# A change to a kernel

A Trainium2 kernel in raw Bass. Each change is traced through the code before it is run; then its result is given, and at the end why.

## The inputs

From the reference program:

~~~python
kernel_name = 'mk_seq_preln_d1_jaxref_r2_2a0788'
~~~

The reference program's inputs, by name, type and shape:

~~~text
L0_attn_x: float32 [4, 2048, 512]
L0_attn_Wq: float32 [512, 1024]
L0_attn_Wk: float32 [512, 1024]
L0_attn_Wv: float32 [512, 1024]
L0_attn_Wo: float32 [1024, 512]
L0_attn_Wa: float32 [512, 16]
L0_attn_ba: float32 [16]
L0_ffn_CB: float32 [512, 512]
L0_ffn_SCB: float32 [512]
L0_ffn_bias: float32 [512]
~~~

## The kernel

This version passes the check below. Parts that the changes do not touch are left out, as marked.

~~~python
import concourse.bass as bass
from concourse import mybir
from contextlib import ExitStack
def gated_linear_attention_block(
    nc: bass.Bass,
    x: bass.AP,
    xT: bass.AP,
    Wq: bass.AP,
    Wk: bass.AP,
    Wv: bass.AP,
    Wo: bass.AP,
    Wa: bass.AP,
# ... lines 13 to 17 left out
):
# ... lines 19 to 22 left out
    B, N, DM = x.shape
    P = Wq.shape[1]
    H = Wa.shape[1]
    DH = P // H
    E = DH + 1
    C = 128
    L = C // 2
    NC = B * N // C
    CB_ = N // C
    KT = DM // 128
    PT = P // 128
    U = 512
# ... lines 35 to 39 left out
    GH = 4
    HH = 2 * GH
    GR = 32
# ... lines 43 to 50 left out
    SQ = 32
    x1_cols = nc.dram_tensor("x1_cols", [NC, C * DM], fp32).ap()
# ... lines 53 to 60 left out
    def row(eng, n):
        if isinstance(n, int):
            return n * C
        at = eng.snap(n * C)
        eng.compute_val(at)
        return at
    def exists(n):
        return not isinstance(n, int) or 0 <= n < NC
    def wait(eng, sem, value):
        if value is not None:
            eng.wait_ge(sem, value)
    def counts(eng, i, per, offsets):
        found = {}
        for d in offsets:
            if isinstance(i, int):
                found[d] = per * (i + d + 1) if i + d >= 0 else None
            else:
                found[d] = eng.snap(per * (i + d + 1))
                eng.compute_val(found[d])
        return found
# ... lines 81 to 88 left out
    with ExitStack() as ctx:
# ... lines 90 to 100 left out
        at_rows = [sb(f"at_rows{b}", [128, P]) for b in range(2)]
# ... lines 102 to 120 left out
        scale = eye8[:, :, :].rearrange("p h c -> p (h c)")
# ... lines 122 to 133 left out
        D = sb("D", [128, H, L])
        M = sb("M", [128, 2, HH, L])
        S = [sb(f"S{b}", [128, PT, E]) for b in range(2)]
# ... lines 137 to 139 left out
        num_sb = [sb(f"num_sb{r}", [128, 2, GH, E]) for r in range(2)]
# ... lines 141 to 148 left out
        raw = pieces(D, 2) + pieces(abc, 2) + pieces(kT, 2) + pieces(qs, 2) \
            + [k[:, U:2 * U]] + pieces(vw[:, HH:H, :], 1) + pieces(M, 2) \
            + pieces(at_rows[0], 2) + pieces(x_in[0], 1) + pieces(x_in[1], 1) \
            + pieces(at_rows[1], 2) + pieces(num_sb[0], 1) + pieces(num_sb[1], 1) \
            + pieces(qT[:, GH:PT, :], 2) + pieces(attn, 2)
        wo_hi, wo_lo = (w[:, 0:PT // KT, :, :].rearrange("p u k n -> p (u k) n") for w in (w_hi, w_lo))
        wf_hi, wf_lo = (w[:, PT // KT, :, :] for w in (w_hi, w_lo))
        oT_hi, oT_lo = ([w[:, 4 - b, 0:2, :].rearrange("p k (j c) -> p (k j) c", c=C) for b in range(2)]
                        for w in (w_hi, w_lo))
        fT_hi, fT_lo = ([w[:, 3, 2 + b, :].rearrange("p (j c) -> p j c", c=C) for b in range(2)] for w in (w_hi, w_lo))
        fT_in = [t.rearrange("p (j c) -> p j c", c=C) for t in pieces(kT, 2)]
        x1t = pieces(D, 2)
        x1 = [t[:, :] for t in relu_t]
# ... lines 162 to 168 stand in the diff
        stats2 = sb("stats2", [128, 6])
        moments2 = sb("moments2", [128, 2])
        vareps2 = sb("vareps2", [128, 1])
        rstd2 = sb("rstd2", [128, 1])
        G = [pb(f"G{b}") for b in range(2)]
        SC = pb("SC", 2)
        NUM = pb("NUM", 2)
        DS = pb("DS", 2)
        W = GH * E
        ZC = 512 - L
        TF = SC[:, :].rearrange("p (a x) -> p a x", a=2)[:, :, 0:KT * L]
        Y = [DS[:, 512:1024], DS[:, 0:512]]
        F = [NUM[:, 512:1024], NUM[:, 0:512]]
        num_banks = NUM[:, :].rearrange("p (a x) -> p a x", a=2)[:, :, 0:W].rearrange("p a (j d) -> p a j d", j=GH)
        sc4 = [SC[:, :].rearrange("p (e x) -> p e x", e=2)[:, :, GH * L * r:GH * L * (r + 1)]
# ... lines 184 to 187 left out
        scale_loaded = sem("scale_loaded")
        scaled = sem("scaled")
        wo_loaded = [sem(f"wo_loaded{u}") for u in range(PT // KT)]
        wf_loaded = sem("wf_loaded")
# ... lines 192 to 196 left out
        rows_loaded = sem("rows_loaded")
# ... lines 198 to 246 left out
        scores_ready = sem("scores_ready")
        M_ready = [sem(f"M_ready{r}") for r in range(2)]
# ... lines 249 to 260 left out
        oT_hi_ready = [sem(f"oT_hi_ready{h}") for h in range(2)]
        oT_lo_ready = [sem(f"oT_lo_ready{h}") for h in range(2)]
# ... lines 263 to 267 left out
        rstd2_ready = sem("rstd2_ready")
        x1n_ready = sem("x1n_ready")
        x1b_ready = sem("x1b_ready")
        x1t_ready = sem("x1t_ready")
        x1t_stored = sem("x1t_stored")
        fT_loaded = sem("fT_loaded")
        fT_ready = sem("fT_ready")
        fT_hi_ready = sem("fT_hi_ready")
        fT_lo_ready = sem("fT_lo_ready")
        F_ready = sem("F_ready")
        y_ready = sem("y_ready")
# ... lines 279 to 282 left out
        def tokens(s):
            return slice(C * s, C * s + C)
        def tiles_of(bank):
# ... lines 286 to 295 stand in the diff
            return t.rearrange("p j (a t) -> p a j t", a=2)
        def twos(r):
            return slice(GH * r, GH * (r + 1))
        def hs(r):
            return slice(HH * r, HH * (r + 1))
        @block.sync
        def _(sp):
# ... lines 303 to 315 left out
                        sp.wait_ge(xnT_ready[s], 1)
                        sp.dma_start(xt[s][:, :], x_rows[C * (2 + s):C * (2 + s) + C, :]).then_inc(x_loaded[s], 16)
            def output_weights(h):
# ... lines 319 to 328 stand in the diff
                sp.wait_ge(qs_ready[0], NC)
                sp.wait_ge(scores_ready, NC)
# ... lines 331 to 339 stand in the diff
            def store_rows(r, n, count):
                here = chunk_at(n)
                sp.wait_ge(attn_ready[r], count)
                for c in range(2):
                    for half in range(2):
                        q = 64 * c + SQ * half
                        sp.dma_start(cols_of(here)[c, r, :, :, SQ * half:SQ * half + SQ],
                                     attn[q:q + SQ, U * r:U * r + U].rearrange("f (b t) -> f b t", t=SQ))\
                            .then_inc(attn_stored[r], 16)
            def cols_of(n):
                return attn_cols[bass.ds(n, 1), :].rearrange("o (c r f b t) -> (o c) r f b t", c=2, r=2, f=SQ, t=L)
# ... lines 351 to 359 stand in the diff
                load_attn(n, b)
                load_x(n, b)
            def chunk_at(n):
                if isinstance(n, int):
                    return n
                at = sp.snap(n)
                sp.compute_val(at)
                return at
            def step(i, pair, b):
                one = counts(sp, i, 1, (-2, -1, 0))
                pairs = counts(sp, pair, 1, (-1, 0, 1))
                p16 = counts(sp, pair, 16, (0,))
                p80 = counts(sp, pair, 80, (1,))
                this_pair, next_pair = chunk_at(pair), chunk_at(pair + 1)
                this, coming = chunk_at(i), chunk_at(i + 1)
                def spread_decays(r, of_pair, c):
                    wait(sp, D_ready[r], one[0 - r])
                    for a in range(2):
                        at = GR * L * (2 * a + c) + HH * L * r
# ... lines 379 to 381 left out
                def products(r, n):
                    wait(sp, qs_ready[r], one[0 - r])
                    wait(sp, pc_ready, one[0])
                    for e in range(2):
                        sp.dma_start(pbc[64 * e:64 * e + 64, twos(r), :],
                                     product_rows[bass.ds(n, 1), HH * C * r:HH * C * (r + 1)]
                                     .rearrange("a (t e c) -> e a t c", e=2, c=C)[e]
                                     .broadcast_to([64, GH, C])).then_inc(pbc_loaded[r], 16)
# ... lines 390 to 400 left out
                def load_rows():
                    for s in range(2):
                        later = row(sp, i + 3 + s)
                        sp.wait_ge(stats_ready, pairs[1])
                        sp.dma_start(xt[s][:, :], x_rows[bass.ds(later, C), :]).then_inc(x_loaded[s], 16)
                def load_columns():
                    sp.wait_ge(xT_lo_ready[1], pairs[1])
                    sp.wait_ge(z_ready, pairs[1])
                    at = (pair + 2) * DM
                    if not isinstance(pair, int):
                        at = sp.snap(at)
# ... lines 412 to 417 left out
                def spread_norm():
                    sp.wait_ge(norm_stored, p16[0])
                    wait(sp, xT_normal, pairs[-1])
# ... lines 421 to 425 left out
                if b == 0 and exists(i):
                    wait(sp, num_ready[0], one[-1])
# ... lines 428 to 437 left out
                if isinstance(i, int) and i == NC:
                    sp.wait_ge(rows_loaded, 128)
                    for h in range(2):
                        sp.wait_ge(oT_lo_ready[h], 1)
# ... lines 442 to 457 left out
                    products(0, coming)
                if isinstance(i, int) and i == NC - 1:
                    sp.wait_ge(wo_lo_ready, KT + 2)
# ... lines 461 to 469 stand in the diff
                    for r in range(2):
                        sp.wait_ge(attn_stored[r], 64)
                    sp.wait_ge(wo_lo_ready, KT)
# ... lines 473 to 488 stand in the diff
                                     .rearrange("o (f b t) -> (o f) b t", f=SQ, t=C)[:, :, q:q + SQ],
# ... lines 490 to 516 stand in the diff
        @block.gpsimd
        def _(pool):
            pool.memset(ident[:, :], 0.0).then_inc(blank, 1)
            pool.memset(eye8[:, :, :], 0.0).then_inc(blank, 1)
# ... lines 521 to 528 left out
            for b in range(2):
                pool.memset(v1[b][:, :, DH:E], 1.0)
# ... lines 531 to 534 left out
            pool.affine_select(out=eye8[:, :, :], in_=eye8[:, :, :], compare_op=ALU.not_equal, fill=1.0,
                               base=0, pattern=[[0, HH], [-1, L]], channel_multiplier=1).then_inc(blank, 1)
            pool.wait_ge(blank, 4)
            pool.affine_select(out=eye8[:, :, :], in_=eye8[:, :, :], compare_op=ALU.not_equal, fill=1.0,
                               base=-L, pattern=[[0, HH], [-1, L]], channel_multiplier=1).then_inc(consts_ready, 1)
            def inverse_deviation(count):
                pool.wait_ge(vareps_ready, count)
                pool.tensor_tensor(moments[:, :, 1], vareps[:, :], minus_half[:, :], ALU.pow).then_inc(rstd_ready, 1)
            def inverse_deviation2(count):
                pool.wait_ge(vareps2_ready, count)
                pool.tensor_tensor(rstd2[:, :], vareps2[:, :], minus_half[:, 0:1], ALU.pow).then_inc(rstd2_ready, 1)
            def step(i, pair, b):
                if b == 0 and exists(i + 2):
                    pairs = counts(pool, pair, 1, (0, 1))
                    p16 = counts(pool, pair, 16, (0,))
# ... lines 550 to 553 left out
                    for kt in range(KT):
                        made = pool.tensor_tensor(x4[:, kt, :, :], x4[:, kt, :, :], norm_b[:, 0, :, :], ALU.subtract)
                    made.then_inc(xT_centred, 1)
                    pool.wait_ge(xT_centred, pairs[0])
                    for kt in range(KT):
# ... lines 559 to 565 stand in the diff
                    inverse_deviation2(1)
            def step2(i, _, b):
                if exists(i):
                    inverse_deviation2(counts(pool, i, 1, (0,))[0])
# ... lines 570 to 574 left out
        def _(act):
            def first_x_hi(s):
                act.wait_ge(xT_kept, s + 1)
                act.activation(xT_hi[:, :, tokens(s)], tiles_of(xT_bank(s)), ACT.Copy).then_inc(xT_hi_ready[s], 1)
            def x_hi(s):
                act.activation(xT_hi[:, :, tokens(s)], xT_in[:, :, tokens(s)], ACT.Copy).then_inc(xT_hi_ready[s], 1)
            def split_hi(n):
                act.wait_ge(raw_loaded[n], 16 * KT)
                for kt in range(KT):
                    act.activation(w_hi[:, order[n], kt, :], raw[KT * n + kt], ACT.Copy).then_inc(w_hi_ready, 1)
            first_x_hi(0)
            split_hi(0)
            first_x_hi(1)
# ... lines 588 to 594 stand in the diff
                for kt in range(KT):
                    act.wait_ge(wf_scaled, kt + 1)
                    act.activation(wf_hi[:, kt, :], raw_wf[kt], ACT.Copy).then_inc(wf_hi_ready, 1)
# ... lines 598 to 605 stand in the diff
                c32 = counts(act, i, 32, (0, 1))
                first, second = isinstance(i, int) and i == -1, isinstance(i, int) and i == 0
                G0, G1 = G
                def copy_kT():
                    act.wait_ge(kT_ready, one[0])
                    held = slice(0 if exists(i) else GH, PT if exists(i - 1) else GH)
                    for a in range(2):
                        act.activation(kT[:, held, stretch(a)], turned_k[a][:, held, :], ACT.Copy)\
                            .then_inc(kT_copied[a], 1)
                def copy_num(r):
                    act.wait_ge(num_ready[r], one[-1 - r])
                    wait(act, attn_ready[r], one[-2 - r])
                    act.activation(num_sb[r][:, :, :, :], num_banks, ACT.Copy).then_inc(num_copied[r], 1)
                def exp_logits():
# ... lines 620 to 622 left out
                    wait(act, one_exp_ready, pairs[0])
# ... lines 624 to 628 left out
                def k1_parts():
                    act.wait_ge(k_unit_ready[1], one[0])
                    wait(act, q_ready[3 if b == 1 else 0], pairs[0])
                    elu_parts(0, G0, exp_k_ready[1])
                def k0_parts():
                    act.wait_ge(k_unit_ready[0], one[1])
                    if b == 1:
                        wait(act, k_ready[0], one[0])
# ... lines 637 to 639 left out
                def q_parts(u):
                    act.wait_ge(q_unit_ready[u], pairs[1] if b == 1 else pairs[0])
                    if u == 0:
                        wait(act, k_ready[1], one[0])
# ... lines 644 to 657 left out
                def chunk_decay(n, counted, products0, products1):
# ... lines 659 to 663 left out
                    if exists(n):
                        act.wait_ge(pbc_loaded[1], products1)
                        wait(act, state_ready[1], counted[-1])
                    act.activation(pc[:, held, :], pbc[:, held, L - 1:C:L], ACT.Copy).then_inc(pc_ready, 1)
# ... lines 668 to 713 left out
                elif b == 1 and exists(i):
                    chunk_decay(i, one, None, c32[0])
                elif exists(i):
# ... lines 717 to 719 left out
                        output_weights_hi(1, range(KT, KT + 2))
                    k0_parts()
                    chunk_decay(i, one, c32[1], c32[0])
# ... lines 723 to 746 stand in the diff
            def x_stats(count16):
                for s in range(2):
                    dve.wait_ge(x_loaded[s], count16)
                    made = nc.vector.bn_stats(stats[:, s, :], xt[s][:, :])
                made.then_inc(stats_ready, 1)
            def x_moments(count):
# ... lines 753 to 755 left out
                dve.wait_ge(moments_ready, count)
                nc.vector.tensor_scalar(vareps[:, :], moments[:, :, 1], LN_EPS, None, ALU.add)\
                    .then_inc(vareps_ready, 1)
            def first_x_normal():
                dve.wait_ge(rstd_ready, 1)
                for s in range(2):
                    nc.vector.tensor_scalar(xt[s][:, :], xt[s][:, :], moments[:, s, 0:1], moments[:, s, 1:2],
                                            ALU.subtract, ALU.mult).then_inc(xn_ready, 1)
            def x_lo(s, count, whole):
                dve.wait_ge(xT_hi_ready[s], count)
                nc.vector.tensor_tensor(xT_lo[:, :, tokens(s)], whole, xT_hi[:, :, tokens(s)].bitcast(fp32),
                                        ALU.subtract).then_inc(xT_lo_ready[s], 1)
            def split_lo(n):
                for kt in range(KT):
                    dve.wait_ge(w_hi_ready, KT * n + kt + 1)
                    nc.vector.tensor_tensor(w_lo[:, order[n], kt, :], raw[KT * n + kt],
                                            w_hi[:, order[n], kt, :].bitcast(fp32), ALU.subtract).then_inc(w_lo_ready, 1)
# ... lines 773 to 785 left out
            nc.vector.tensor_scalar(wa[:, :, 0:H], wa_raw[:, :, :], 1.0, None, ALU.mult).then_inc(wa_ready, 1)
            for g in range(0, 128, GR):
                made = nc.vector.tensor_scalar(minus_ba[g:g + H, :], ba_c[g:g + H, :], -1.0, -SHIFT,
                                               ALU.mult, ALU.add)
            made.then_inc(ba_ready, 1)
            split_lo(1)
            def output_weights_lo(kts):
                for kt in kts:
                    dve.wait_ge(wo_hi_ready, kt + 1)
                    nc.vector.tensor_tensor(wo_lo[:, kt, :], raw_wo[kt], wo_hi[:, kt, :].bitcast(fp32),
                                            ALU.subtract).then_inc(wo_lo_ready, 1)
            def ffn_weights_lo():
                for kt in range(KT):
                    dve.wait_ge(wf_hi_ready, kt + 1)
# ... lines 800 to 810 stand in the diff
                nc.vector.tensor_tensor(x1[b], Y[b], x_in[b][:, :], ALU.add).then_inc(x1_ready, 1)
                dve.wait_ge(x1_ready, count)
                nc.vector.bn_stats(stats2[:, :], x1[b]).then_inc(stats2_ready, 1)
            def residual_deviation(count, biased=None):
                dve.wait_ge(stats2_ready, count)
                if biased is not None:
                    with_bias(biased)
                nc.vector.bn_aggr(moments2[:, :], stats2[:, :]).then_inc(moments2_ready, 1)
                dve.wait_ge(moments2_ready, count)
                nc.vector.tensor_scalar(vareps2[:, :], moments2[:, 1:2], LN_EPS, None, ALU.add)\
# ... lines 821 to 829 stand in the diff
                pairs = counts(dve, pair, 1, (-1, 0, 1, 2))
                x16 = counts(dve, pair, 16, (-1, 0, 1, 2))
                c32 = counts(dve, i, 32, (-1, 0, 1))
                a64 = counts(dve, i, 64, (-3, -2))
                p80 = counts(dve, pair, 80, (0,))
# ... lines 835 to 840 left out
                def elu_q(u, buffer):
                    dve.wait_ge(exp_q_ready[u], pairs[1] if b == 1 else pairs[0])
                    wait(dve, scores_ready, one[0])
                    wait(dve, qs_ready[u // 2], one[0] if b == 1 else one[-1])
# ... lines 845 to 847 left out
                def weighted_v(r, count, before, held):
                    dve.wait_ge(v_ready[r], count)
                    dve.wait_ge(D_ready[r], count)
                    wait(dve, delta_ready[r], before)
                    nc.vector.tensor_tensor(vw[:, hs(r), :], v1[held][:, hs(r), :],
                                            D[:, hs(r), L - 1:L].broadcast_to([128, HH, E]),
                                            ALU.mult).then_inc(vw_ready[r], 1)
# ... lines 855 to 858 left out
                def state(r):
                    dve.wait_ge(delta_ready[r], one[0 - r])
                    dve.wait_ge(pc_ready, one[0])
                    wait(dve, inter_ready[r], one[-1 - r])
                    if r == 0 and b == 1 and exists(i + 1):
                        dve.wait_ge(z_ready, pairs[1])
                    wait(dve, carry_ready[r], one[-1 - r])
# ... lines 866 to 870 left out
                    nc.vector.tensor_tensor(S_part[:, twos(r), :], S_mid[:, twos(r), :], spread_over(pc, r, 1),
                                            ALU.mult).then_inc(mid_scaled[r], 1)
# ... lines 873 to 875 left out
                def carried_on(r):
                    dve.wait_ge(pc_ready, one[1])
                    dve.wait_ge(state_ready[r], one[0 - r])
                    nc.vector.tensor_tensor(S_part[:, twos(r), :], S[o][:, twos(r), :], spread_over(pc, r, 0),
                                            ALU.mult).then_inc(carry_ready[r], 1)
                def masked(r):
                    dve.wait_ge(scores_ready, one[0])
                    dve.wait_ge(D_ready[r], one[0 - r])
                    wait(dve, num_ready[r], one[-1 - r])
                    nc.vector.tensor_tensor(m4[r], sc4[r], D[:, hs(r), :].rearrange("p (j e) c -> p e j c", e=2), ALU.mult)\
                        .then_inc(M_ready[r], 1)
                def scaled_q(r):
                    dve.wait_ge(pbc_loaded[r], c32[0 - r])
                    wait(dve, inter_ready[r], one[-1 - r])
                    for u in range(2 * r, 2 * r + 2):
                        dve.wait_ge(q_ready[u], pairs[-1] if r == 1 and b == 0 else pairs[0])
                    nc.vector.tensor_tensor(qs[:, twos(r), :], qT[:, twos(r), tokens(b ^ r)], pbc[:, twos(r), :],
                                            ALU.mult).then_inc(qs_ready[r], 1)
                def normalised(r):
                    h8 = hs(r)
                    dve.wait_ge(num_copied[r], one[-1 - r])
                    nc.vector.tensor_scalar(den[:, h8].rearrange("p (a j) -> p a j", a=2), num_sb[r][:, :, :, DH], DEN_EPS,
# ... lines 898 to 901 left out
                    nc.vector.tensor_tensor(num_sb[r][:, :, :, 0:DH], num_sb[r][:, :, :, 0:DH],
                                            rden[:, h8].rearrange("p (a j o) -> p a j o", a=2, o=1)
                                            .broadcast_to([128, 2, GH, DH]), ALU.mult).then_inc(num_normal[r], 1)
# ... lines 905 to 911 stand in the diff
                    wait(dve, exp_z_ready, pairs[0])
                    nc.vector.tensor_scalar(logits[:, :], DS[:, ZC:512], 1.0, None, ALU.mult).then_inc(logits_ready, 1)
                def decays():
                    dve.wait_ge(exp_z_ready, pairs[1])
                    nc.vector.tensor_scalar(one_exp[:, :], exp_z[:, :], 1.0, None, ALU.add).then_inc(one_exp_ready, 1)
                    wait(dve, decay_stored, p80[0])
# ... lines 918 to 920 left out
                    nc.vector.tensor_tensor_scan(pT[:, :], aT[:, :], zeros[:, :], keep[:, bass.ds(pair + 1, 1)],
                                                 ALU.mult, ALU.add).then_inc(pT_ready, 1)
                    dve.wait_ge(pT_ready, pairs[1])
                    nc.vector.memset(aT[:, 0:1], 0.0).then_inc(decay_ready, 1)
                def decay_matrix(r):
                    dve.wait_ge(abc_loaded[r], c32[1 - r])
                    wait(dve, M_ready[r], one[0 - r])
                    wait(dve, vw_ready[r], one[0 - r])
                    nc.vector.tensor_tensor_scan(
                        D[:, hs(r), :].rearrange("p h c -> p (h c)"), abc[:, HH * L * r:HH * L * (r + 1)],
                        eye8[:, :, :].rearrange("p h c -> p (h c)"), 0.0, ALU.mult, ALU.add).then_inc(D_ready[r], 1)
                gates = b == 1 and exists(i + 1)
                normal = b == 1 and exists(i + 3) and not first
# ... lines 934 to 958 left out
                    decays()
                for r in (1, 0):
                    if exists(i - r):
# ... lines 962 to 969 stand in the diff
                        x_lo(1, pairs[1], xT_in[:, :, tokens(1)])
                    if not second:
                        elu_k(1, 0)
# ... lines 973 to 982 left out
                if gates:
# ... lines 984 to 988 left out
                    if normal:
                        x_stats(x16[2])
                        dve.wait_ge(stats_ready, pairs[2])
                        dve.wait_ge(norm_stored, x16[0])
# ... lines 993 to 996 left out
                    if first:
                        split_lo(3)
                        x_stats(x16[2])
# ... lines 1000 to 1003 left out
                elif exists(i + 1):
# ... lines 1005 to 1009 left out
                    elu_k(0, 1)
                for r in (1, 0):
                    if exists(i - r) and exists(i + 1 - r):
# ... lines 1013 to 1018 stand in the diff
            def step2(i, _, b):
# ... lines 1020 to 1044 stand in the diff
                    if exists(i - 4):
                        wait(dve, y_stored, y16[-4])
                    nc.vector.tensor_tensor(y[1 - b], F[1 - b], x1b[1 - b], ALU.add).then_inc(y_ready, 1)
# ... lines 1048 to 1055 stand in the diff
                        dve.wait_ge(bias_loaded, 16)
                    residual_deviation(one[0], 1 - b)
                if isinstance(i, int) and i == 1:
                    ffn_weights_lo()
            steps(dve, step2, 1, NC + 3)
        @block.tensor
        def _(pe):
# ... lines 1063 to 1071 left out
            def halves_turned(to, j, rows):
                turned = []
                for a in range(2):
                    ps = slice(64 * a, 64 * a + 64)
                    turned.append(nc.tensor.transpose(to[a][:, L * j:L * j + L], rows[ps, 128 * j:128 * j + 128],
                                                      ident[ps, ps]))
                return turned
# ... lines 1079 to 1100 left out
            def step(i, pair, b):
# ... lines 1102 to 1130 left out
                def transposes():
                    count = due("k transposed", one[0])
                    for r in range(2):
                        if exists(i - 1 - r):
                            pe.wait_ge(M_ready[r], one[-1 - r])
                            pe.wait_ge(qs_ready[r], one[-1 - r])
                            pe.wait_ge(mid_ready[r], one[-1 - r])
                    if exists(i - 1):
# ... lines 1139 to 1141 left out
                        wait(pe, num_copied[0], one[-2])
# ... lines 1143 to 1147 left out
                    if exists(i):
                        pe.wait_ge(q_ready[0], pairs[0])
                        pe.wait_ge(k_ready[0], count)
# ... lines 1151 to 1159 left out
                def carried(r):
                    if not (exists(i) or exists(i - 1)):
                        pe.wait_ge(M_ready[r], one[-1 - r])
# ... lines 1163 to 1165 left out
                    if r == 0 and exists(i - 2):
                        count = due("carried", one[-2])
# ... lines 1168 to 1177 left out
                def within(r):
                    count = due(f"within{r}", one[-1 - r])
# ... lines 1180 to 1189 left out
                def delta(r):
                    if r == 0:
                        count = due("delta", one[0])
# ... lines 1193 to 1205 left out
                def scores():
                    count = due("scores", one[0])
# ... lines 1208 to 1212 left out
                    for r in (1, 0):
                        if exists(i - r):
                            for j in range(GH):
                                for e in range(2):
                                    for a in range(2):
                                        ps = slice(64 * e, 64 * e + 64)
                                        ts = slice(L * a, L * a + L)
                                        at = U * e + GH * L * r + L * j
# ... lines 1221 to 1224 left out
                    made.then_inc(scores_ready, 1)
# ... lines 1226 to 1250 left out
                def k0_unit():
                    if b == 1:
                        wait(pe, exp_k_ready[1], one[0])
# ... lines 1254 to 1292 left out
                if b == 1 and exists(i + 1):
# ... lines 1294 to 1296 left out
                    wait(pe, v_ready[1], one[0])
# ... lines 1298 to 1309 left out
                if isinstance(i, int) and i == NC:
                    for a in range(2):
                        pe.wait_ge(oT_lo_ready[a], 1)
# ... lines 1313 to 1316 left out
            steps(pe, step, -1, NC + 2, (PE_FIRST, PE_LAST))
            def step2(i, _, b):
                one = counts(pe, i, 1, (-4, -2, 0))
# ... lines 1320 to 1325 stand in the diff
                    wait(pe, x1_ready, one[-2])
# ... lines 1327 to 1337 stand in the diff
                    if exists(i - 4):
                        wait(pe, y_ready, one[-4])
                    else:
                        pe.wait_ge(num_copied[1], NC)
                    ffn_product(one[-2], b)
                if isinstance(i, int) and i == NC:
                    pe.wait_ge(y_ready, NC - 2)
# ... lines 1345 to 1365 left out
~~~

## The check

Each version is built for the chip and then run in the instruction-level simulator with its race detector on. The run must end, and the outputs must be finite and agree with the reference within bounds. A version can fail by a data race, a semaphore race, a deadlock, NaN or inf, wrong values, a read of memory that it has not written, or a refusal by the build. The simulator fills memory that was never written with NaN and refuses most reads of bytes that still belong to an earlier tile. The race detector takes semaphore waits and drains, with what follows from them, as order. Queue order serves between TensorE's matmuls and transposes, except in the row-tile case below; on another engine it does not order a compute instruction's write after an earlier compute instruction's read, whatever the distance. It also counts as data races, when nothing orders them, two engines on one PSUM bank and 32-partition quadrant, reads included; two matmuls from different row tiles of one tiling mode into one bank and quadrant; and two Pool instructions in which different Q7 cores both read or both write the same 16 partitions, the cores being counted from each operand's start partition. A wait on an engine's compute instruction covers its earlier compute instructions. Most reads of SBUF or PSUM bytes last written under another tensor's name are refused, padding included.

## Change 1, to the kernel above

~~~diff
--- before.py
+++ after.py
@@ -162,7 +162,7 @@
         x1b = [t[:, :] for t in exp_t]
         x1n = pieces(k, 2)
         y = [t[:, :] for t in xt]
-        at_cols = [t[:, :].rearrange("p (h a j t) -> p h a j t", h=2, a=2, t=L) for t in at_rows]
+        at_cols = [t[:, :].rearrange("p (r a j t) -> p r a j t", r=2, a=2, t=L) for t in at_rows]
         raw_wo = pieces(at_rows[0], 2) + pieces(x_in[0], 1) + pieces(x_in[1], 1) + pieces(at_rows[1], 2) \
             + pieces(xt[0], 1) + pieces(xt[1], 1)
         raw_wf = pieces(abc, 2) + pieces(qT[:, 0:GH, :], 2)
@@ -286,10 +286,10 @@
             return bank.rearrange("p (k c) -> p k c", c=C)
         def stretch(a):
             return slice(L * a, L * a + L)
-        def turned_in(b, h):
-            return at_cols[b][:, h, :, :, :].rearrange("p a j t -> p j a t")
-        def turned_out(t, h):
-            return t[:, GH * h:GH * h + GH, :].rearrange("p j (a t) -> p j a t", a=2)
+        def turned_in(b, r):
+            return at_cols[b][:, r, :, :, :].rearrange("p a j t -> p j a t")
+        def turned_out(t, r):
+            return t[:, GH * r:GH * r + GH, :].rearrange("p j (a t) -> p j a t", a=2)
         def both_of(banks):
             return banks.rearrange("p a (j t) -> p a j t", t=L)
         def by_stretch(t):
@@ -319,10 +319,7 @@
                 sp.wait_ge(w_lo_ready, NU * KT)
                 sp.wait_ge(stats_ready, NC // 2)
                 for kt in range(KT * h, KT * h + KT):
-                    for e in range(2):
-                        for r in range(2):
-                            to, at = SQ * (2 * e + r), DH * (HH * r + 2 * (kt - KT * h) + e) + SQ * h
-                            sp.dma_start(raw_wo[kt][to:to + SQ, :], Wo[at:at + SQ, :]).then_inc(wo_loaded[h], 16)
+                    sp.dma_start(raw_wo[kt], Wo[128 * kt:128 * kt + 128, :]).then_inc(wo_loaded[h], 16)
             def ffn_weights():
                 for r in range(2):
                     sp.wait_ge(D_ready[r], NC)
@@ -331,9 +328,7 @@
                 sp.dma_start(scale, SCB.rearrange("(a n) -> a n", a=1).broadcast_to([128, DM]))\
                     .then_inc(scale_loaded, 16)
                 for kt in range(KT):
-                    for x in range(4):
-                        at = 128 * x + SQ * kt
-                        sp.dma_start(raw_wf[kt][x:128:4, :], CBT[at:at + SQ, :]).then_inc(wf_loaded, 16)
+                    sp.dma_start(raw_wf[kt], CBT[128 * kt:128 * kt + 128, :]).then_inc(wf_loaded, 16)
                 sp.wait_ge(xT_normal, NC // 2 - 1)
                 sp.dma_start(bias_b[:, :], bias.rearrange("(a n) -> a n", a=1).broadcast_to([128, DM]))\
                     .then_inc(bias_loaded, 16)
@@ -351,9 +346,9 @@
             def load_attn(n, b):
                 for a in range(2):
                     for e in range(2):
-                        sp.dma_start(at_cols[b][64 * e:64 * e + 64, :, a, :, :].rearrange("p h j t -> p h (j t)"),
+                        sp.dma_start(at_cols[b][64 * e:64 * e + 64, :, a, :, :].rearrange("p r j t -> p r (j t)"),
                                      cols_of(n)[a ^ e, :, :, :, :]
-                                     .rearrange("r f (h a j) t -> a (r f) h (j t)", h=2, a=2)[a]).then_inc(rows_loaded, 16)
+                                     .rearrange("r f (h a j) t -> a (f h) r (j t)", h=2, a=2)[a]).then_inc(rows_loaded, 16)
             def load_x(n, b):
                 sp.dma_start(x_in[b][:, :], x_rows[bass.ds(row(sp, n), C), :]).then_inc(xin_loaded, 16)
             def load(n, b):
@@ -461,9 +456,10 @@
                     sp.wait_ge(rows_loaded, 64)
                     sp.wait_ge(xin_loaded, 16)
                     load(1, 1)
-                    ffn_weights()
                 if exists(i - 1):
                     store_rows(0, i - 1, one[-1])
+                if isinstance(i, int) and i == NC:
+                    ffn_weights()
                 if isinstance(i, int) and i == NC - 4:
                     output_weights(0)
                 if isinstance(i, int) and i == NC - 2:
@@ -473,16 +469,16 @@
                     load(0, 0)
             steps(sp, step, -1, NC + 2)
             def step2(i, _, b):
-                one = counts(sp, i, 1, (-3, -1, 0))
-                x16 = counts(sp, i, 16, (-2, 0))
-                r64 = counts(sp, i, 64, (-1, 1))
+                one = counts(sp, i, 1, (-3, -2, -1, 0))
+                x16 = counts(sp, i, 16, (-3, 0))
+                r64 = counts(sp, i, 64, (-2, 1))
                 y16 = counts(sp, i, 16, (-4,))
                 if isinstance(i, int) and i == 1:
                     for r in range(2):
                         sp.wait_ge(attn_stored[r], 64 * NC)
-                turning = exists(i - 1) and exists(i)
+                turning = exists(i - 2) and exists(i)
                 if turning:
-                    sp.wait_ge(x1t_ready, one[-1])
+                    sp.wait_ge(x1t_ready, one[-2])
                     for g in range(4):
                         q = SQ * g
                         sp.dma_start(x1_cols[bass.ds(chunk_at(i - 1), 1), :]
@@ -490,27 +486,26 @@
                                      x1t[1 - b][q:q + SQ, :].rearrange("f (b t) -> f b t", t=SQ)).then_inc(x1t_stored, 16)
                 if exists(i + 2):
                     sp.wait_ge(rows_loaded, r64[1])
-                    for h in range(2):
-                        sp.wait_ge(oT_lo_ready[h], one[0])
+                    for r in range(2):
+                        sp.wait_ge(oT_lo_ready[r], one[0])
                     load_attn(chunk_at(i + 2), b)
+                if turning:
+                    sp.wait_ge(x1t_stored, r64[-2])
+                    if isinstance(i, int) and i == 2:
+                        sp.wait_ge(scores_ready, NC + 1)
+                    if exists(i - 3):
+                        wait(sp, fT_loaded, x16[-3])
+                        wait(sp, fT_lo_ready, one[-3])
+                    sp.dma_start(fT_in[1 - b].rearrange("p j c -> p (j c)"),
+                                 x1_cols[bass.ds(chunk_at(i - 1), 1), :].rearrange("o (p c) -> (o p) c", p=128))\
+                        .then_inc(fT_loaded, 16)
                 if exists(i + 1):
                     sp.wait_ge(xin_loaded, x16[0])
                     sp.wait_ge(x1_ready, one[-1])
                     load_x(chunk_at(i + 1), 1 - b)
-                if turning:
-                    sp.wait_ge(x1t_stored, r64[-1])
-                    if isinstance(i, int) and i == 1:
-                        sp.wait_ge(scores_ready, NC + 1)
-                    if exists(i - 2):
-                        wait(sp, fT_loaded, x16[-2])
-                    if exists(i - 3):
-                        wait(sp, fT_lo_ready, one[-3])
-                    sp.dma_start(fT_in[1 - b].rearrange("p j c -> p (j c)"),
-                                 x1_cols[bass.ds(chunk_at(i - 1), 1), :].rearrange("o (p c) -> (o p) c", p=128))\
-                        .then_inc(fT_loaded, 16)
                 if exists(i - 3):
                     wait(sp, y_stored, y16[-4])
-                    wait(sp, y_ready, counts(sp, i, 1, (-3,))[-3])
+                    wait(sp, y_ready, one[-3])
                     sp.dma_start(out_rows[bass.ds(row(sp, i - 3), C), :], y[1 - b]).then_inc(y_stored, 16)
             steps(sp, step2, 1, NC + 3)
             sp.wait_ge(y_stored, 16 * NC)
@@ -559,7 +554,7 @@
                         made = pool.tensor_tensor(x4[:, kt, :, :], x4[:, kt, :, :], norm_b[:, 1, :, :], ALU.mult)
                     made.then_inc(xT_normal, 1)
                 if isinstance(i, int) and i == NC:
-                    pool.wait_ge(wf_loaded, 64 * KT)
+                    pool.wait_ge(wf_loaded, 16 * KT)
                     pool.wait_ge(scaled, 1)
                     for kt in range(KT):
                         pool.tensor_tensor(raw_wf[kt], raw_wf[kt], scale, ALU.mult).then_inc(wf_scaled, 1)
@@ -588,7 +583,7 @@
             split_hi(1)
             def output_weights_hi(h, kts):
                 act.wait_ge(q_unit_ready[2 * h + 1], NC // 2)
-                act.wait_ge(wo_loaded[h], 64 * KT)
+                act.wait_ge(wo_loaded[h], 16 * KT)
                 for kt in kts:
                     act.activation(wo_hi[:, kt, :], raw_wo[kt], ACT.Copy).then_inc(wo_hi_ready, 1)
             def ffn_weights_hi():
@@ -598,8 +593,8 @@
             def rows_hi(count64, product, b):
                 act.wait_ge(rows_loaded, count64)
                 wait(act, Y_ready, product)
-                for h in range(2):
-                    act.activation(turned_out(oT_hi[b], h), turned_in(b, h), ACT.Copy).then_inc(oT_hi_ready[h], 1)
+                for r in range(2):
+                    act.activation(turned_out(oT_hi[b], r), turned_in(b, r), ACT.Copy).then_inc(oT_hi_ready[r], 1)
             def step(i, pair, b):
                 one = counts(act, i, 1, (-3, -2, -1, 0, 1))
                 pairs = counts(act, pair, 1, (0, 1))
@@ -723,24 +718,28 @@
                     if closing:
                         output_weights_hi(1, range(KT + 2, PT))
                     copy_v(0)
-                if isinstance(i, int) and i == NC + 1:
-                    ffn_weights_hi()
             steps(act, step, -1, NC + 2)
             def step2(i, _, b):
                 one = counts(act, i, 1, (-4, -1))
-                x16 = counts(act, i, 16, (-2,))
+                x16 = counts(act, i, 16, (-3,))
                 r64 = counts(act, i, 64, (1,))
-                if exists(i - 2):
-                    act.wait_ge(fT_loaded, x16[-2])
+                def turned_hi(count, of):
+                    act.wait_ge(fT_ready, count)
+                    act.activation(by_stretch(fT_hi[of]), both_of(TF), ACT.Copy).then_inc(fT_hi_ready, 1)
+                if exists(i + 1):
+                    rows_hi(r64[1], one[-1], 1 - b)
+                if isinstance(i, int) and i == 1:
+                    ffn_weights_hi()
+                if isinstance(i, int) and i == 2:
+                    turned_hi(1, 0)
+                elif exists(i - 2):
+                    act.wait_ge(fT_loaded, x16[-3])
                     if exists(i - 4):
                         wait(act, F_ready, one[-4])
                     act.activation(fT_hi[b], fT_in[b], ACT.Copy).then_inc(fT_hi_ready, 1)
-                if exists(i + 1):
-                    rows_hi(r64[1], one[-1], 1 - b)
                 if isinstance(i, int) and i == NC:
-                    act.wait_ge(fT_ready, 1)
                     act.wait_ge(F_ready, NC - 2)
-                    act.activation(by_stretch(fT_hi[1 - b]), both_of(TF), ACT.Copy).then_inc(fT_hi_ready, 1)
+                    turned_hi(2, 1 - b)
             steps(act, step2, 1, NC + 1)
         @block.vector
         def _(dve):
@@ -800,11 +799,11 @@
                     nc.vector.tensor_tensor(wf_lo[:, kt, :], raw_wf[kt], wf_hi[:, kt, :].bitcast(fp32),
                                             ALU.subtract).then_inc(wf_lo_ready, 1)
             def rows_lo(count, b):
-                for h in range(2):
-                    dve.wait_ge(oT_hi_ready[h], count)
-                    nc.vector.tensor_tensor(turned_out(oT_lo[b], h), turned_in(b, h),
-                                            turned_out(oT_hi[b], h).bitcast(fp32),
-                                            ALU.subtract).then_inc(oT_lo_ready[h], 1)
+                for r in range(2):
+                    dve.wait_ge(oT_hi_ready[r], count)
+                    nc.vector.tensor_tensor(turned_out(oT_lo[b], r), turned_in(b, r),
+                                            turned_out(oT_hi[b], r).bitcast(fp32),
+                                            ALU.subtract).then_inc(oT_lo_ready[r], 1)
             def residual(count, count16, b):
                 dve.wait_ge(Y_ready, count)
                 dve.wait_ge(xin_loaded, count16)
@@ -821,9 +820,9 @@
                     .then_inc(vareps2_ready, 1)
             def with_bias(b):
                 nc.vector.tensor_tensor(x1b[b], x1[b], bias_b[:, :], ALU.add).then_inc(x1b_ready, 1)
-            def residual_normal(count, rows, normal):
+            def residual_normal(count, b):
                 dve.wait_ge(rstd2_ready, count)
-                nc.vector.tensor_scalar(normal, rows, moments2[:, 0:1], rstd2[:, :],
+                nc.vector.tensor_scalar(x1n[b], x1[b], moments2[:, 0:1], rstd2[:, :],
                                         ALU.subtract, ALU.mult).then_inc(x1n_ready, 1)
             def step(i, pair, b):
                 one = counts(dve, i, 1, (-3, -2, -1, 0, 1))
@@ -905,7 +904,7 @@
                     wait(dve, attn_stored[r], a64[-2 - r])
                     dve.wait_ge(num_normal[r], one[-1 - r])
                     nc.vector.transpose(attn[:, U * r:U * r + U].rearrange("p (h b t) -> p h b t", h=2, t=SQ),
-                                        num_sb[r][:, :, :, 0:DH].rearrange("p a j (h f) -> p h (a j) f", h=2))\
+                                        num_sb[r][:, :, :, 0:DH].rearrange("p a j (f h) -> p h (a j) f", h=2))\
                         .then_inc(attn_ready[r], 1)
                 def keep_logits():
                     dve.wait_ge(z_ready, pairs[1])
@@ -962,8 +961,6 @@
                         scaled_q(r)
                 if isinstance(i, int) and i == NC:
                     rows_lo(2, 1)
-                    dve.wait_ge(scale_loaded, 16)
-                    nc.vector.tensor_scalar(scale, scale, 1.0 / 127.0, None, ALU.mult).then_inc(scaled, 1)
                     normalised(1)
                 if exists(i):
                     if gates:
@@ -1013,6 +1010,8 @@
                         carried_on(r)
                 if isinstance(i, int) and i == NC + 1:
                     normalised(1)
+                    dve.wait_ge(scale_loaded, 16)
+                    nc.vector.tensor_scalar(scale, scale, 1.0 / 127.0, None, ALU.mult).then_inc(scaled, 1)
                     residual(1, 16, 0)
                     residual_deviation(1)
             steps(dve, step, -1, NC + 2)
@@ -1020,25 +1019,29 @@
                 one = counts(dve, i, 1, (-3, -2, -1, 0, 1))
                 x16 = counts(dve, i, 16, (0,))
                 y16 = counts(dve, i, 16, (-4,))
-                r64 = counts(dve, i, 64, (-3,))
-                if isinstance(i, int) and i == NC:
-                    residual_normal(NC, x1[1 - b].rearrange("p (x j f) -> p x j f", x=4, f=SQ),
-                                    x1n[1 - b].rearrange("p (j f x) -> p x j f", x=4, f=SQ))
-                elif exists(i - 1):
-                    residual_normal(one[-1], x1[1 - b], x1n[1 - b])
-                if exists(i - 1) and exists(i):
+                r64 = counts(dve, i, 64, (-4,))
+                def turned_lo(count, of):
+                    dve.wait_ge(fT_hi_ready, count)
+                    nc.vector.tensor_tensor(by_stretch(fT_lo[of]), both_of(TF), by_stretch(fT_hi[of]).bitcast(fp32),
+                                            ALU.subtract).then_inc(fT_lo_ready, 1)
+                if exists(i - 1):
+                    residual_normal(one[-1], 1 - b)
+                if exists(i - 2) and exists(i):
                     dve.wait_ge(x1n_ready, one[-1])
-                    if exists(i - 3):
-                        wait(dve, x1t_stored, r64[-3])
-                    nc.vector.transpose(x1t[1 - b], x1n[1 - b]).then_inc(x1t_ready, 1)
-                if exists(i - 2) and exists(i - 1):
+                    if exists(i - 4):
+                        wait(dve, x1t_stored, r64[-4])
+                    nc.vector.transpose(x1t[1 - b].rearrange("p (x b t) -> p x b t", x=4, t=SQ),
+                                        x1n[1 - b].rearrange("p (b f x) -> p x b f", f=SQ, x=4)).then_inc(x1t_ready, 1)
+                if exists(i + 1):
+                    rows_lo(one[1], 1 - b)
+                if isinstance(i, int) and i == 2:
+                    turned_lo(1, 0)
+                elif exists(i - 2) and exists(i - 1):
                     dve.wait_ge(fT_hi_ready, one[-2])
                     nc.vector.tensor_tensor(fT_lo[b], fT_in[b], fT_hi[b].bitcast(fp32), ALU.subtract)\
                         .then_inc(fT_lo_ready, 1)
                 if isinstance(i, int) and i == NC:
-                    dve.wait_ge(fT_hi_ready, NC)
-                    nc.vector.tensor_tensor(by_stretch(fT_lo[1 - b]), both_of(TF), by_stretch(fT_hi[1 - b]).bitcast(fp32),
-                                            ALU.subtract).then_inc(fT_lo_ready, 1)
+                    turned_lo(NC, 1 - b)
                 if exists(i - 3):
                     dve.wait_ge(F_ready, one[-3])
                     dve.wait_ge(x1b_ready, one[-3])
@@ -1048,8 +1051,6 @@
                 if isinstance(i, int) and i == NC:
                     dve.wait_ge(y_ready, NC - 2)
                     with_bias(1 - b)
-                if exists(i + 1):
-                    rows_lo(one[1], 1 - b)
                 if exists(i):
                     residual(one[0], x16[0], b)
                     if isinstance(i, int) and i == 1:
@@ -1320,6 +1321,14 @@
                 def ffn_product(count, of):
                     pe.wait_ge(fT_lo_ready, count)
                     passes(F[of], (fT_hi[of], fT_lo[of]), (wf_hi, wf_lo), range(KT), KT).then_inc(F_ready, 1)
+                def turn(count, of):
+                    pe.wait_ge(x1n_ready, count)
+                    for j in range(KT):
+                        turned = halves_turned([TF[:, a, :] for a in range(2)], j, x1n[of])
+                    turned[1].then_inc(fT_ready, 1)
+                if isinstance(i, int) and i == 2:
+                    pe.wait_ge(M_ready[1], NC)
+                    turn(1, 0)
                 if exists(i):
                     for h in range(2):
                         pe.wait_ge(oT_lo_ready[h], one[0])
@@ -1327,11 +1336,8 @@
                     for h in range(2):
                         output_product(h, b)
                 if isinstance(i, int) and i == NC:
-                    pe.wait_ge(M_ready[1], NC)
-                    pe.wait_ge(x1n_ready, NC)
-                    for j in range(KT):
-                        turned = halves_turned([TF[:, a, :] for a in range(2)], j, x1n[1 - b])
-                    turned[1].then_inc(fT_ready, 1)
+                    pe.wait_ge(fT_lo_ready, 1)
+                    turn(NC, 1 - b)
                 if isinstance(i, int) and i == 2:
                     pe.wait_ge(wf_lo_ready, KT)
                 if exists(i - 2):
~~~

### Trace

1. The diff in order:
 - `at_cols`, `turned_in` and `turned_out`: index h becomes r.
 - `output_weights`: one 128-row DMA per kt into `raw_wo`. `ffn_weights`: one per kt into `raw_wf`.
 - `load_attn`: source partitions `(f h)`, free index r.
 - `ffn_weights()` moves from sp step NC-1 to NC, after `store_rows(0)`.
 - sp step2: turning starts at i=2, new counts, `load_x` goes last.
 - pool and act: `wf_loaded` and `wo_loaded` waits become `16 * KT`.
 - act: `ffn_weights_hi` moves to step2 i=1, `rows_hi` goes first, `turned_hi` runs at i=2 and i=NC.
 - dve: `(f h)` transpose input, `scale` multiply moves to NC+1, strided x1 transpose, `turned_lo`, earlier `rows_lo`.
 - PE: `turn` at i=2 and NC through `TF` (the SC banks).

2. Attention layout. DH is 64, so `(f h)` gives feature d=2f+h. The transpose writes block (h,a,j) with f on partitions, and `store_rows` keeps (f,(h a j),t). In `cols_of`, f steps 1024 elements and h steps 512. Since 1024 = 2*512, `(f h)` merges and its partition index is 2f+h = d. The destination is 64e+d, with index (r,a,j,t). `turned_out` places (r,j) at tile 4r+j. The head is 8r+2j+e, taken from the old row formula, so the Wo row is 64(8r+2j+e)+d = 128(4r+j)+64e+d. That is exactly `128 * kt + p`, so the layouts agree.

3. FFN layout. Input `(b f x)` has feature 128b+4f+x and output blocks are (x b). The store puts it at f*2048+(4x+b)*128+token. Reading 512 elements per partition gives p=4f+x, j=b, hence feature 128j+p. The CBT rows are `128 * kt` plus p. The PE route `x1n[of]` columns 128j..128j+127 also yields 128j+p, so chunks 0 and NC-1 match without the old reordering. The 4-D shapes are [128,4,4,32] on both sides of the DVE transpose, 32x32 blocks in SBUF. The dimension counts are equal.

4. DMA counts. Wo: kt covers four values per h, 4*16=64=`16 * KT`. Wf: also 64. All increments are needed, so no partial total passes.

5. Does moving `ffn_weights` strand anyone? At sp step NC, `store_rows(0, NC-1)` needs `attn_ready[0]`=NC, from `normalised(0)`. DVE no longer waits on `scale_loaded` in step NC, only in NC+1 after `normalised(1)`. Pool waits `wf_loaded` 64 and `scaled` 1, and both arrive before DVE's `residual(1, 16, 0)` needs anything of Pool. The `D_ready`, `qs_ready` and `scores_ready` waits guarding abc, eye8 and qT[0:4] travel with the function. No cycle.

6. First trips, where b is the parity of i. DVE i=1: `residual_normal(1,0)`, no transpose, `rows_lo(3,0)`, residual of chunk 1, `ffn_weights_lo`. Act i=1: `rows_hi(192,1,0)`, then the wf high parts; `wf_scaled` comes from Pool. PE i=1: product of chunk 1 after `oT_lo_ready` 2.
 DVE i=2: `x1n_ready` 2, x1t[1] transposed, `x1t_ready`=1. sp i=2 waits `one[-2]`=1, stores chunk 1, waits `x1t_stored` 64, loads fT_in[1], `fT_loaded`=16. Act i=3 (b=1) waits `x16[-3]`=16 and reads fT_in[1]. Consistent.

7. PE i=2: `M_ready[1]` NC, then `turn(1,0)` with `x1n_ready` 1. Are the SC banks free? The last masked read of scores raises `M_ready[1]` to NC, so yes. Half a reads row tile 64a and writes `TF[:, a, :]`, a bank of its own, so two row tiles never share a bank. Act waits `fT_ready` 1 and DVE waits `fT_hi_ready` 1, so the two readers of the banks are ordered too. The signal sits on the last transpose; the Trainium skill's TensorE page says matmuls start and complete in program order.

8. Is x1n[0] overwritten under PE? Chunk 2 is written at DVE i=3. DVE i=2 already passed `turned_lo(1,0)`, which follows act's read, which follows `fT_ready` 1. Closed. For x1n[1] the reader is DVE's own transpose at i=2 and the writer is DVE at i=4. `rstd2_ready` 4 follows Pool, which follows `vareps2_ready` 4 of DVE i=3, a later instruction than the transpose. Closed.

9. Middle trip i=6 (b=0): DVE writes x1t[1] for chunk 5. The previous user, chunk 3, brings `x1t_stored` to 192, and `r64[-4]`=64*3=192. sp waits `x1t_stored` 320 for chunk 5, then `fT_loaded` 64 and `fT_lo_ready` 4 before overwriting fT_in[1]. Chunk 3's low part is the fourth increment. Act waits `fT_loaded` 64 for chunk 4 and `F_ready` 3 for chunk 2's product, the last reader of fT_hi[0]. PE uses `fT_lo_ready` 5 for chunk 4. All match. sp waits for each earlier load or store to finish before the next, so these shared semaphores are not filled by a later DMA.

10. Does the new order deadlock? sp i waits `fT_lo_ready` i-2, made at DVE i-1 before its residual. DVE's residual at i needs the x load from sp i-1, whose waits reach DVE i-1's transpose and otherwise only DVE i-2. `rows_hi` at i needs rows loaded at sp i-1 and `Y_ready` i from PE i-1. PE i-1 needs `oT_lo_ready` i from DVE i-2. Every dependence points backwards or to an earlier line of the same trip. At i=2, PE's wait for `wf_lo_ready` follows its output product, and the weights need only act and DVE i=1.

11. Last trip i=NC. Act waits `fT_loaded` 16(NC-2), equal to the loads for chunks 1..NC-2, and raises `fT_hi_ready` to NC-1. Then come `F_ready` NC-2 and `fT_ready` 2. PE first waits `fT_lo_ready` 1, so both TF readers of chunk 0 are finished; then it turns x1n[1-b] at `x1n_ready` NC. DVE's `turned_lo(NC, 1-b)` makes `fT_lo_ready` NC. The final product's lines are left out, but its sources and counts keep their meaning.

12. First writes: fT_hi[0] and fT_lo[0] are fully written for chunk 0 from TF (2*4*64=512 columns). fT_in[0] is first written at sp i=3, after the `scores_ready` NC+1 wait of i=2, and before act reads it at i=4. Chunk 0 of `x1_cols` is neither stored nor read. The peeling inside `steps` is left out; i=2 needs to be an integer, as `exists(i - 4)` already demands of the early trips.

13. Forecast: no fault found. The riskiest new access is PE's early write of the SC banks at i=2 and their reuse at NC. It is closed by `pe.wait_ge(M_ready[1], NC)` and `pe.wait_ge(fT_lo_ready, 1)`. The permutations of weights and activations agree, so the version should pass.

Verdict before the run: it passes the check (chance of passing: 88 in 100).

### Result

The version passed the check. It also gave the right result on a Trainium2 chip.

## Why change 1 passed

A near version failed with a data race:

~~~text
RaceCondition: Single-core race (core 0)
WRITE(k) without proper synchronization with prior op READ(k) which is PE instruction #15940, but this WRITE is only synchronized with PE instructions through #15939.
Prior Instruction I-4900 :  PE Matmult wait:S[x1n_ready]>=1 out=[dt.float32@SC_set:[[1024, 128], [1, 64]]] in=[dt.float32@ident_set:[[128, 64], [1, 64]], dt.float32@k_set+512:[[1024, 64], [1, 128]]] start_tensor_calc=True stop_tensor_calc=True is_transpose=True tile_size=(64, 128) tile_position=(0, 0) 
[cut]
~~~

From that version to this one:

~~~diff
--- before.py
+++ after.py
@@ -1322,12 +1322,12 @@
                     pe.wait_ge(fT_lo_ready, count)
                     passes(F[of], (fT_hi[of], fT_lo[of]), (wf_hi, wf_lo), range(KT), KT).then_inc(F_ready, 1)
-                def turn(count):
+                def turn(count, of):
                     pe.wait_ge(x1n_ready, count)
                     for j in range(KT):
-                        turned = halves_turned([TF[:, a, :] for a in range(2)], j, x1n[1 - b])
+                        turned = halves_turned([TF[:, a, :] for a in range(2)], j, x1n[of])
                     turned[1].then_inc(fT_ready, 1)
                 if isinstance(i, int) and i == 2:
                     pe.wait_ge(M_ready[1], NC)
-                    turn(1)
+                    turn(1, 0)
                 if exists(i):
                     for h in range(2):
@@ -1338,5 +1338,5 @@
                 if isinstance(i, int) and i == NC:
                     pe.wait_ge(fT_lo_ready, 1)
-                    turn(NC)
+                    turn(NC, 1 - b)
                 if isinstance(i, int) and i == 2:
                     pe.wait_ge(wf_lo_ready, KT)
~~~

The easiest place to break is the new early transpose on PE at i=2. There `turn(1, 0)` waits for `x1n_ready` 1 and reads `x1n[0]`, which DVE filled with chunk 0 at i=1. At that same i=2, b is 0 and DVE's `residual_normal(one[-1], 1 - b)` writes chunk 1 into `x1n[1]`.

The near version read `x1n[1 - b]`, that is `x1n[1]`, behind the same wait for 1. The message shows this operand as `k_set+512`, the second half of k, with `wait:S[x1n_ready]>=1`. DVE's write there only raises the count to 2, so nothing ordered it with the PE read. The message does not name the writing instruction; that write is the likely one. The operand was also the wrong chunk for `fT_hi[0]`.

With `x1n[of]` and of=0, the count 1 covers the write that is read. The next writer of `x1n[0]` is DVE at i=3. It comes after `turned_lo(1, 0)`, whose `fT_hi_ready` 1 follows act's wait for `fT_ready` 1, raised by PE's last transpose. At i=NC the expression `1 - b` is right, since chunk NC-1 lies there and the wait is for NC.

The deciding rule, from the code and the message: a count raised by a compute instruction covers the write that it counts and that engine's earlier compute instructions, not a later write, and a reuse by another engine must be ordered after the reader, by waits or drains and what follows from them.

The trace in hindsight. The forecast was right. Step 8 decided it: it paired PE's read of `x1n[0]` with DVE's next write at i=3 and closed the pair through `fT_ready`, `fT_hi_ready` and `turned_lo`. Steps 6 and 7 supplied the parity and the wait for 1.

One detail of step 1 is false: in sp step2 `load_x` now follows the turning load, but it does not go last, since the store to `out_rows` still comes after it. Nothing else in the trace rests on that. The recounts agree: `r64[-4]` is 192 at i=6, `x1t_stored` reaches 320, `fT_lo_ready` 4 belongs to chunk 3, and act's `fT_hi_ready` is NC-1 before its last `turned_hi`.

Step 12 rested on the unprinted peeling in `steps`, and step 11 on unprinted lines of the last product. The pass settles both for this run, along with the weight and activation permutations of steps 2 and 3.

To carry over. When a tail step with double buffers selected by parity is copied to an early trip, work out the buffer index at that trip, match the awaited count to the write of that very buffer, and follow the chain from the new read to the buffer's next write.
